# A change to a kernel

A Trainium2 kernel in raw Bass. Each change is traced through the code before it is run; then its result is given, and at the end why.

## The inputs

The reference program's inputs, by name, type and shape:

~~~text
L0_attn_feat_patch: float32 [2, 2048, 256]
L0_attn_ln_w: float32 [256]
L0_attn_ln_b: float32 [256]
L0_attn_in_proj_W: float32 [96, 256]
L0_attn_conv_w: float32 [96, 1, 3]
L0_attn_conv_b: float32 [96]
L0_attn_x_proj_W: float32 [38, 96]
L0_attn_dt_proj_W: float32 [96, 6]
L0_attn_dt_proj_b: float32 [96]
L0_attn_A_log: float32 [96, 16]
L0_attn_D_param: float32 [96]
L0_attn_out_proj_W: float32 [256, 96]
L0_ffn_router_w: float32 [8, 256]
L0_ffn_gate_up_proj: float32 [8, 256, 1024]
L0_ffn_down_proj: float32 [8, 512, 256]
L0_ffn_shared_gate_w: float32 [256, 512]
L0_ffn_shared_up_w: float32 [256, 512]
L0_ffn_shared_down_w: float32 [512, 256]
L0_c: float32 [2, 256]
L0_wmod: float32 [256, 1536]
~~~

## The kernel

This version passes the check below. Parts that the changes do not touch are left out, as marked.

~~~python
import concourse.bass as bass
from concourse import mybir
from contextlib import ExitStack
F32 = mybir.dt.float32
BF16 = mybir.dt.bfloat16
I32 = mybir.dt.int32
ALU = mybir.AluOpType
ACT = mybir.ActivationFunctionType
AX = mybir.AxisListType
P = 128
B, L, D = 2, 2048, 256
DI, NS, RK = 96, 16, 6
E, FF = 8, 512
KD, KF = D // P, FF // P
CH = 512
NC = L // CH
TPC = CH // P
U = B * TPC
NT = B * L // P
# ... lines 20 to 23 left out
RT = NT + E - 1
SR = 3 * B * NS
EW = KD * 2 * FF + KF * D
# ... lines 27 to 29 left out
LAST_SLOTS = FIRST + 3 * (U - 1) + RES + 1
PROJ = {1 + 3 * k: k for k in range(U // 2)}
STATS = 12
CONV, SILU, SPLIT, ABS, LOG_IN, LOG, STEP, STEP_U = 0, 1, 4, 16, 17, 18, 19, 20
ITEM = {2 + 3 * k: k for k in range(5)}
ITEMS = 5
SPLIT_OPS = 7
# ... lines 37 to 43 stand in the diff
        self.eng, self.sem, self.off, self.n = eng, sem, 0, 0
        self.met = None
    def inc(self, ins):
        ins.then_inc(self.sem, 1)
        self.n += 1
        return self.n
    def wait(self, n=None):
        self.eng.wait_ge(self.sem, self.off + (self.n if n is None else n))
        if self.met is not None:
            self.eng.sem_inc(self.met, 1)
    def link(self, ins):
        self.inc(ins)
        self.wait()
# ... lines 57 to 61 left out
def flat(ap):
    return ap.rearrange("p a n -> p (a n)")
def adaln_block(nc, x, lnw, lnb, inW, convw, convb, xW, dtW, dtb, alog, dpar, outW, rW, guW, dnW,
                sgW, suW, sdW, cond, wmod, consts, selc, out):
    ctx = ExitStack()
    with ctx:
        def sb(name, shape, dt=F32):
# ... lines 69 to 76 stand in the diff
        WRh = WR[:, 0:E * EW // 2].bitcast(BF16)
        WRl = WR[:, E * EW // 2:E * EW].bitcast(BF16)
# ... lines 79 to 89 stand in the diff
        aT = sb("aT", [P, 2, 2, KF, P], BF16)
        tmp = sb("tmp", [P, 2, D])
        yb = sb("yb", [P, 2, D])
        h2s = sb("h2s", [P, 2, D])
        st = sb("st", [P, U, 6])
        mv = sb("mv", [P, 2, U, 2])
        rs = sb("rs", [P, 2, U])
        nm = sb("nm", [P, 2, U])
        LG = sb("LG", [P, NT, E])
# ... lines 99 to 107 stand in the diff
            n = 1
            for s in shape:
                n *= s
            ap = WR[:, at[0]:at[0] + n]
            at[0] += n
            if len(shape) == 1:
                return ap
            names = "abcd"[:len(shape)]
            return ap.rearrange(f"p ({' '.join(names)}) -> p {' '.join(names)}",
                                **{k: v for k, v in zip(names, shape)})
        XIN = carve(2, L + 2)
        MODA = carve(B, 3, D)
# ... lines 120 to 141 left out
        spl = carve(2, CH)
# ... lines 143 to 151 left out
        assert at[0] <= E * EW
        at[0] = base_dyn
        z = carve(U, D)
        zT = carve(B, KD, CH)
        cT, scT = carve(KD, B), carve(KD, B)
        cB = carve(KD, B, P)
        assert at[0] <= E * EW
        HF = H[:, TPC:NT // B, :].rearrange("p t d -> p (t d)")
        inR = HF[:, 0:3 * D].rearrange("p (k d) -> p k d", k=3)
        xR = HF[:, 768:768 + 6 * P].rearrange("p (m x d) -> p m x d", m=3, x=2)
        dtR = HF[:, 1536:1536 + 2 * B * RK].rearrange("p (x r) -> p x r", x=2)
        outR = HF[:, 1600:1600 + 3 * KD * P].rearrange("p (k m d) -> p k m d", k=KD, m=3)
# ... lines 164 to 175 stand in the diff
        block = ctx.enter_context(nc.Block())
        def tok(c, u):
            if u < 0:
                c, u = c - 1, u + U
            return (u // TPC) * (NT // B) + c * TPC + u % TPC
        def batch(u):
            return u % U // TPC
        def Rt(c, u):
            return flat(R[:, bass.ds(tok(c, u), 1), :])
        def Ht(c, u):
            return flat(H[:, bass.ds(tok(c, u), 1), :])
# ... lines 187 to 190 left out
        def ww(c, X):
            return flat(H[:, bass.ds(NT // B + c * TPC + X * TPC // 2, TPC // 2), :])
        SLOT = [R[:, b * NT // B:b * NT // B + 2 * TPC, :].rearrange("p t d -> p (t d)") for b in range(B)]
        spill = [nc.dram_tensor(f"spill{b}", [P, 2 * TPC * D], F32, kind="Internal").ap() for b in range(B)]
        LATE = (E - 2) * EW // 2
        STAGES = ((SLOT[0], SLOT[1]),
                  (WR[:, LATE:LATE + KD * 2 * FF], WR[:, LATE + KD * 2 * FF:LATE + EW]),
                  (WR[:, E * EW // 2 + LATE:E * EW // 2 + LATE + KD * 2 * FF],
                   WR[:, E * EW // 2 + LATE + KD * 2 * FF:E * EW]))
        STAGE = [e % 3 for e in range(E - 2)] + [0, 0]
        def raw(e):
# ... lines 202 to 207 stand in the diff
            return W[:, KD * 2 * FF + k * D:KD * 2 * FF + (k + 1) * D]
        SMALL = [0]
        def walk(slot, c, n, slots=NTILE):
            for j in range(slots):
                slot(c, n, j)
        def lead(pro_slot, part):
            for j in range(*((0, 8), (8, 14), (14, PRO_SLOTS))[part]):
# ... lines 215 to 220 stand in the diff
                return None
            return u
        def reused(c, i):
            return not isinstance(c, int) or c >= 1 or i >= 2
        def scanned(c):
            return not isinstance(c, int) or c < NC
        def expert_at(c, j):
            e, r = divmod(j - EXPERTS_FROM, EXPERTS_EVERY)
# ... lines 229 to 238 left out
        def _(sp):
            def small(dst, src):
                sp.dma_start(dst, src).then_inc(S["sm"], 16)
                SMALL[0] += 16
            xv = x.rearrange("b (j p) d -> p b j d", p=P)
            for b in range(B):
                sp.dma_start(R[:, b * NT // B:(b + 1) * NT // B, :], xv[:, b]).then_inc(S["x"], 16)
            sp.dma_start(CST[:, :], consts).then_inc(S["cst"], 16)
            sp.dma_start(SELF[0:SR, :], selc).then_inc(S["cst"], 16)
            sp.dma_start(WM, wmod.rearrange("(k p) n -> p k n", p=P)).then_inc(S["wm"], 16)
            for k in range(KD):
                for b in range(B):
                    sp.dma_start(cT[:, k, b:b + 1], cond[b, k * P:(k + 1) * P].rearrange("(p a) -> p a", a=1)) \
                        .then_inc(S["wm"], 16)
            sp.wait_ge(S["z0"], 1)
# ... lines 254 to 280 left out
            def rows(x_, p0, p1, d0):
# ... lines 282 to 286 left out
                    small(par[p0:p1, x_, 5:6], dpar[d0:d0 + n].rearrange("(p a) -> p a", a=1))
            rows(0, 0, DI, 0)
            rows(0, DI, P, 0)
            rows(1, 0, D1B, D1A)
            rows(1, D1B, P, D1A)
            small(Apar[0:DI, 0:NA], alog)
# ... lines 293 to 300 stand in the diff
                sp.dma_start(wgu(STG, k, 1), suW[k * P:(k + 1) * P, :]).then_inc(S["ws"], 16)
            sp.dma_start(STG[:, KD * 2 * FF:EW].rearrange("p (k n) -> p k n", k=KF),
                         sdW.rearrange("(k p) n -> p k n", p=P)).then_inc(S["ws"], 16)
            sp.wait_ge(S["r3"], 2 * U)
            for b in range(B):
                sp.dma_start(spill[b], SLOT[b]).then_inc(S["spl"], 16)
            sp.wait_ge(S["spl"], 16 * B)
            sp.wait_ge(S["x1"], NT)
            sp.wait_ge(S["st"], NC * NTILE)
            for e in range(E):
                before = [d for d in range(e) if STAGE[d] == STAGE[e]]
                if before:
                    sp.wait_ge(S["wlg"], before[-1] + 1)
                sp.dma_start(raw(e)[0][:, 0:KD * 2 * FF].rearrange("p (k n) -> p k n", k=KD),
                             guW[e].rearrange("(k p) n -> p k n", p=P)).then_inc(landed(e, 0)[0], 16)
                if before:
                    sp.wait_ge(S["wld"], before[-1] + 1)
                sp.dma_start(raw(e)[1][:, 0:KF * D].rearrange("p (k n) -> p k n", k=KF),
                             dnW[e].rearrange("(k p) n -> p k n", p=P)).then_inc(landed(e, 1)[0], 16)
            sp.wait_ge(S["wlg"], E)
# ... lines 321 to 343 stand in the diff
            gp.wait_ge(S["gates"], 1)
            ch.met = S["holdp"]
            b0 = ch.n
            with gp.Fori(0, NC // 2) as c:
                ch.loop(b0, c, 2 * U)
                for u in range(U):
                    gp.wait_ge(S["h1"], c * U + u + 1)
                    gp.sem_inc(S["holdp"], 1)
                    ch.link(nc.gpsimd.tensor_tensor(tmp[:, u % 2, :], Ht(c, u),
                                                    MODA[:, u // TPC, GA, :], ALU.mult))
                    ch.link(nc.gpsimd.tensor_tensor(Rt(c, u), Rt(c, u), tmp[:, u % 2, :], ALU.add))
            ch.end(b0, 2 * U, NC // 2)
            gp.sem_inc(S["r0"], 1)
            def pro_slot(c, n, j):
# ... lines 358 to 361 left out
                if k >= 5 and c is not None:
                    gp.wait_ge(S["st"], c * NTILE + j + 1)
                    gp.sem_inc(S["holdp"], 1)
                src, dst = bc[0:SR, a, :], flat(BsCs[0:SR, bass.ds(n, 1), a, :])
                if k == 0:
                    gp.wait_ge(S["pv"], n * ITEMS + 1 + a)
                    gp.sem_inc(S["holdp"], 1)
# ... lines 369 to 379 left out
                else:
                    T_.tensor_copy(flat(BsCs[2 * q:3 * q, bass.ds(n, 1), a, :]), spl[2 * q:3 * q, 1, :]) \
                        .then_inc(S["bs"], 1)
                    gp.wait_ge(S["bs"], n * 2 + a + 1)
                    gp.sem_inc(S["holdp"], 1)
            def scan_tile(c, i):
                gp.wait_ge(S["sc"], c * NTILE + i + 1)
                gp.wait_ge(S["cs"], c * NTILE + i + 1)
                if reused(c, i):
                    gp.wait_ge(S["y"], c * NTILE + i - 1)
# ... lines 390 to 392 left out
            def ffn_input(f, u):
                q = f * U
                gp.wait_ge(S["n3"], q + u + 1)
                gp.sem_inc(S["holdp"], 1)
                ch.link(nc.gpsimd.tensor_tensor(Ht(f, u), Ht(f, u), MODB[:, batch(u), CB - 3, :], ALU.mult))
                if there(f, u - 2):
                    gp.wait_ge(S["ht"], q + u - 1)
                    gp.sem_inc(S["holdp"], 1)
                nc.gpsimd.tensor_tensor(h2s[:, u % 2, :], Ht(f, u), MODB[:, batch(u), SB - 3, :], ALU.add) \
                    .then_inc(S["h2"], 1)
                gp.wait_ge(S["h2"], q + u + 1)
                gp.sem_inc(S["holdp"], 1)
                nc.gpsimd.tensor_tensor(Ht(f, u), Ht(f, u), MODB[:, batch(u), SB - 3, :], ALU.add) \
                    .then_inc(S["h3"], 1)
            def slot(c, n, j):
# ... lines 408 to 413 left out
                if (e := expert_at(c, j)) is not None:
                    gp.wait_ge(S["wh"], 2 * e + 1)
                    if e >= E - 2:
                        gp.wait_ge(S["wld"], E - 2)
                    lo, hi = e * EW, e * EW + KD * 2 * FF
                    nc.gpsimd.tensor_tensor(WRl[:, lo:hi], raw(e)[0][:, 0:KD * 2 * FF], WRh[:, lo:hi], ALU.subtract) \
                        .then_inc(S["wlg"], 1)
            for part in range(3):
                lead(pro_slot, part)
            walk(slot, 0, 1)
            walk(slot, 1, 2)
            b0, per = ch.n, U + 2 * (SPLIT_OPS - 1)
            with gp.Fori(2, NC - 1) as c:
                ch.loop(b0, c - 2, per)
                walk(slot, c, c + 1)
# ... lines 429 to 448 stand in the diff
            nc.scalar.activation(scT[:, :, :], cT[:, :, :], ACT.Silu).then_inc(S["a0"], 1)
            def root(c, which, rvs, sqs):
                act.wait_ge(S[rvs], c + 1)
                nc.scalar.activation(rs[:, which, :], rs[:, which, :], ACT.Sqrt).then_inc(S[sqs], 1)
            def normed(c, nms):
                act.wait_ge(S[nms], c + 1)
                act.sem_inc(S["holda"], 1)
            def normalise_x(c):
                act.wait_ge(S["nm1"], c * 2 + 2)
                act.sem_inc(S["holda"], 1)
# ... lines 459 to 467 left out
            def front(c):
# ... lines 469 to 476 left out
                act.sem_inc(S["holda"], 1)
# ... lines 478 to 483 left out
            act.wait_ge(S["sm"], SMALL[0])
            nc.scalar.activation(Apar[:, :], Apar[:, :], ACT.Exp).then_inc(S["a0"], 1)
            act.wait_ge(S["m0"], 1)
            act.wait_ge(S["t0"], 1)
# ... lines 488 to 492 left out
            def pro_slot(c, n, j):
                if j == SILU:
                    for X in range(2):
                        act.wait_ge(S["cv"], n * 2 + X + 1)
                        act.sem_inc(S["holda"], 1)
                        nc.scalar.activation(uu(n, X), cv[:, X, :], ACT.Silu, bias=par[:, X, 3:4]).then_inc(S["u"], 1)
                if (k := ITEM.get(j - 1)) is not None:
                    act.wait_ge(S["pi"], n * ITEMS + k + 1)
                    if k < 2:
                        nc.scalar.activation(bc[0:SR, k, :], PS[0:SR, item_bank(c), :], ACT.Copy).then_inc(S["pv"], 1)
                    elif k == 2:
                        nc.scalar.activation(dr[0:B * RK, :], PS[0:B * RK, item_bank(c), :], ACT.Copy).then_inc(S["pv"], 1)
                    else:
                        nc.scalar.activation(vz[:, k - 3, :], PS[:, item_bank(c), :], ACT.Identity, bias=par[:, k - 3, 4:5]) \
                            .then_inc(S["pv"], 1)
                if j == ABS:
                    act.wait_ge(S["pv"], n * ITEMS + ITEMS)
                    for X in range(2):
                        nc.scalar.activation(et[:, X, :], vz[:, X, :], ACT.Abs).then_inc(S["ab"], 1)
                    for X in range(2):
                        act.wait_ge(S["ab"], n * 2 + X + 1)
                        nc.scalar.activation(et[:, X, :], et[:, X, :], ACT.Exp, scale=-1.0).then_inc(S["ex"], 1)
                if j == LOG:
                    for X in range(2):
                        act.wait_ge(S["wl"], n * 2 + X + 1)
                        nc.scalar.activation(cv[:, X, :], cv[:, X, :], ACT.Ln).then_inc(S["sp"], 1)
            def scan_tile(c, i):
# ... lines 520 to 524 left out
                act.sem_inc(S["holda"], 1)
# ... lines 526 to 534 left out
            def ffn_slot(f, j):
                q = f * U
                if (u := tile_at(f, j, HID_HI)) is not None:
                    act.wait_ge(S["atp"], q + u + 1)
                    nc.scalar.activation(flat(aT[:, u % 2, 0, :, :]), PS[:, 6, :], ACT.Copy).then_inc(S["atv"], 1)
                if (u := tile_at(f, j, IN_HI)) is not None:
                    act.wait_ge(S["ht"], q + u + 1)
                    nc.scalar.activation(flat(hT[:, u % 2, 0, :, :]), PS[:, 6, 0:D], ACT.Copy).then_inc(S["htv"], 1)
                if (u := tile_at(f, j, TANH)) is not None:
                    act.wait_ge(S["gg"], q + u + 1)
# ... lines 545 to 555 left out
            def split_expert(e):
                if e >= E - 2:
                    act.wait_ge(S["wlg"], E - 2)
                    act.wait_ge(S["wld"], E - 2)
# ... lines 560 to 562 left out
            def slot(c, n, j):
# ... lines 564 to 573 left out
            act.wait_ge(S["ws"], 16 * (2 * KD + 1))
# ... lines 575 to 577 left out
            act.wait_ge(S["wsl"], 2)
# ... lines 579 to 584 left out
            act.wait_ge(S["s1"], 1)
# ... lines 586 to 588 left out
            for t in range(NT):
                nc.scalar.activation(H[:, t, :], H[:, t, :], ACT.Copy, scale=S1[:, t:t + 1]).then_inc(S["xr"], 1)
            def step5(s, par_):
                if not isinstance(s, int) or s < RT:
                    act.wait_ge(S["ht5"], s + 1)
                    nc.scalar.activation(flat(hT[:, par_, 0, :, :]), PS[:, 2, 0:D], ACT.Copy).then_inc(S["htv5"], 1)
                if not isinstance(s, int) or 1 <= s <= RT:
                    act.wait_ge(S["gu5"], s)
                    nc.scalar.activation(sg[:, 1 - par_, :], PS[:, 4 * (1 - par_), :], ACT.Tanh, scale=0.5) \
                        .then_inc(S["sg5"], 1)
                if not isinstance(s, int) or 2 <= s <= RT + 1:
                    act.wait_ge(S["at5"], s - 1)
                    nc.scalar.activation(flat(aT[:, par_, 0, :, :]), PS[:, 6, :], ACT.Copy).then_inc(S["atv5"], 1)
            for s in range(3):
                step5(s, s % 2)
            with act.Fori(0, (RT - 3) // 2) as k:
                for s in range(2):
# ... lines 606 to 616 stand in the diff
            ch = Chain(v, S["dch"])
            ch.link(V.memset(HF[:, 0:ROWS_END], 0.0))
            ch.link(V.memset(XIN[:, :, :], 0.0))
# ... lines 620 to 626 stand in the diff
                ch.inc(V.bn_stats(stx[:, t, :], R[:, tok(t // U, t % U), :]))
            v.wait_ge(S["a0"], 1)
            V.tensor_copy(cB[:, :, :, :], scT[:, :, :].unsqueeze(3).to_broadcast([P, KD, B, P])).then_inc(S["b0"], 1)
            for t in range(NT):
                ch.wait(n0 + t + 1)
                ch.inc(V.bn_aggr(mvx[:, t, :], stx[:, t, :]))
            ch.wait()
            ch.link(V.tensor_scalar(rsx[:, :], mvx[:, :, 1], EPS, None, ALU.add))
            V.reciprocal(rsx[:, :], rsx[:, :]).then_inc(S["rv1"], 1)
            v.wait_ge(S["cst"], 32)
# ... lines 637 to 653 left out
            def norm_in(c):
                V.tensor_copy(rs[:, 0, :], rsx[:, bass.ds(c * U, U)]).then_inc(S["nm1"], 1)
                V.tensor_copy(nm[:, 0, :], nmx[:, bass.ds(c * U, U)]).then_inc(S["nm1"], 1)
            def modulate(c):
# ... lines 658 to 661 left out
                for u in range(U):
                    ch.wait(n0 + u + 1)
                    V.tensor_tensor(Ht(c, u), Ht(c, u), MODA[:, u // TPC, SA, :], ALU.add).then_inc(S["h1"], 1)
            def stats_h(c):
# ... lines 666 to 668 left out
                if ch.met is not None:
                    v.sem_inc(S["holdv"], 1)
# ... lines 671 to 692 left out
            v.sem_inc(S["mev"], 1)
            modulate(0)
            norm_in(1)
            v.wait_ge(S["t0"], 1)
# ... lines 697 to 712 left out
            v.sem_inc(S["e0"], 1)
# ... lines 714 to 719 left out
            v.sem_inc(S["m1"], 1)
# ... lines 721 to 730 left out
            v.sem_inc(S["gates"], 1)
            stats_h(0)
            ch.met = S["holdv"]
            b0, per = ch.n, 2 * U + 1 + U
# ... lines 735 to 741 left out
            def pro_slot(c, n, j):
                if j in (CONV, CONV + 1):
# ... lines 744 to 747 left out
                    V.scalar_tensor_tensor(cv[:, X, :], XIN[:, X, bass.ds(n * CH + 2, CH)], par[:, X, 2:3],
                                           cv[:, X, :], ALU.mult, ALU.add).then_inc(S["cv"], 1)
                if j == ABS:
                    v.wait_ge(S["pv"], n * ITEMS + ITEMS)
                    for X in range(2):
                        V.tensor_scalar(dl(n, X), vz[:, X, :], 0.0, None, ALU.max).then_inc(S["mx"], 1)
                if j == LOG_IN:
                    for X in range(2):
                        v.wait_ge(S["ex"], n * 2 + X + 1)
                        ch.link(V.tensor_scalar(cv[:, X, :], et[:, X, :], 1.0, None, ALU.add))
                        V.scalar_tensor_tensor(et[:, X, :], cv[:, X, :], -1.0, et[:, X, :], ALU.add, ALU.subtract) \
                            .then_inc(S["wl"], 1)
# ... lines 760 to 775 left out
            def scan_tile(c, i):
# ... lines 777 to 783 left out
                V.tensor_tensor_scan(hs[:, i % 2, :], dA[:, i % 2, :], PS[:, i % 2, :], state[:, i:i + 1],
                                     ALU.mult, ALU.add).then_inc(S["sc"], 1)
                if i == NA:
                    y_out(c, 0)
            def proj_slot(c, f, j):
                if j == 0:
                    y_out(f, 1)
                if (k := proj_in(c, j)) is not None:
                    bank = proj_bank(c, k)
                    v.wait_ge(S["o"], f * U + 2 * k + 2)
                    for u in (2 * k, 2 * k + 1):
                        ch.link(V.tensor_tensor(yb[:, u % 2, :], PS[:, bank, (u % 2) * D:(u % 2 + 1) * D],
                                                MODA[:, u // TPC, GA, :], ALU.mult))
                        V.tensor_tensor(Rt(f, u), Rt(f, u), yb[:, u % 2, :], ALU.add).then_inc(S["x1"], 1)
                if j == STATS:
# ... lines 799 to 802 left out
                    v.sem_inc(S["holdv"], 1)
# ... lines 804 to 807 left out
            def ffn_slot(f, j):
                q = f * U
                if (u := tile_at(f, j, HID_HI)) is not None:
                    v.wait_ge(S["atv"], q + u + 1)
                    V.tensor_tensor(flat(aT[:, u % 2, 1, :, :]), PS[:, 6, :], flat(aT[:, u % 2, 0, :, :]),
                                    ALU.subtract).then_inc(S["atl"], 1)
                if (u := tile_at(f, j, IN_HI)) is not None:
                    v.wait_ge(S["htv"], q + u + 1)
                    V.tensor_tensor(flat(hT[:, u % 2, 1, :, :]), PS[:, 6, 0:D], flat(hT[:, u % 2, 0, :, :]),
                                    ALU.subtract).then_inc(S["htl"], 1)
                if (u := tile_at(f, j, HID)) is not None:
                    v.wait_ge(S["rt"], q + u + 1)
                    V.tensor_copy(flat(LG[:, bass.ds(tok(f, u), 1), :]), PS[:, 7, 0:E]).then_inc(S["lgc"], 1)
# ... lines 821 to 824 left out
                    V.tensor_tensor(av[:, p, :], av[:, p, :], PS[:, 4, :], ALU.mult).then_inc(S["a"], 1)
                if (u := tile_at(f, j, RES)) is not None:
                    v.wait_ge(S["y3"], q + u + 1)
                    ch.link(V.tensor_tensor(tmp[:, u % 2, :], PS[:, 7, D:2 * D], MODB[:, batch(u), GB - 3, :], ALU.mult))
                    V.tensor_tensor(Rt(f, u), Rt(f, u), tmp[:, u % 2, :], ALU.add).then_inc(S["r3"], 1)
            def low_parts(lo, hi, src, n, half):
                V.scalar_tensor_tensor(lo, src, 0.5 if half else 1.0, hi, ALU.mult, ALU.subtract).then_inc(S[n], 1)
            def split_expert(e):
                v.wait_ge(S["wh"], 2 * e + 2)
                if e >= E - 2:
                    v.wait_ge(S["wlg"], E - 2)
                lo, hi = e * EW + KD * 2 * FF, (e + 1) * EW
                low_parts(WRl[:, lo:hi], WRh[:, lo:hi], raw(e)[1][:, 0:KF * D], "wld", True)
            def slot(c, n, j):
# ... lines 839 to 842 left out
                if isinstance(c, int) and c == 0 and j < U * (NC - NC // 2):
                    late, u = NC // 2 + j // U, j % U
                    ch.link(V.tensor_tensor(yb[:, j % 2, :], Ht(late, u), MODA[:, u // TPC, GA, :], ALU.mult))
                    V.tensor_tensor(Rt(late, u), Rt(late, u), yb[:, j % 2, :], ALU.add).then_inc(S["r0l"], 1)
# ... lines 847 to 857 left out
            v.wait_ge(S["wsh"], 2)
# ... lines 859 to 862 left out
            v.wait_ge(S["wsl"], 2)
            walk(slot, 0, 1)
            walk(slot, 1, 2)
            b0 = ch.n
# ... lines 867 to 876 left out
            oh = flat(sg[:, :, :])[:, 0:NT * E].rearrange("p (t e) -> p t e", e=E)
            eq = flat(sg[:, :, :])[:, NT * E:2 * NT * E].rearrange("p (t e) -> p t e", e=E)
            rk = flat(av[:, :, :])[:, 0:NT * E].rearrange("p (t e) -> p t e", e=E)
            cum = flat(av[:, :, :])[:, NT * E:2 * NT * E].rearrange("p (e t) -> p e t", e=E)
            scr = h2s[:, :, :].rearrange("p a d -> p (a d)")
# ... lines 882 to 884 left out
            v.sem_inc(S["s1"], 1)
            mx = yb[:, 0, 0:NT]
# ... lines 887 to 894 left out
            v.sem_inc(S["oh"], 1)
            v.wait_ge(S["rk"], 1)
# ... lines 897 to 904 left out
            nti = yb[:, 0, 64:64 + E]
            ends = yb[:, 0, 80:80 + E]
            offs = yb[:, 0, 96:96 + E]
            ch.link(V.tensor_tensor(cmp_, inc_[:, :, NT - 1:NT].to_broadcast([P, E, NT]), jrow, ALU.is_gt))
            ch.link(V.tensor_reduce(nti, cmp_, axis=AX.X, op=ALU.add))
            ch.link(V.tensor_tensor_scan(ends, one[:, 0:E], nti, 0.0, ALU.mult, ALU.add))
            ch.link(V.tensor_tensor(offs, ends, nti, ALU.subtract))
            ch.link(V.tensor_scalar(offs, offs, float(P), None, ALU.mult))
            ch.link(V.tensor_tensor(inc_, inc_, cum, ALU.subtract))
            ch.link(V.tensor_tensor(inc_, inc_, offs.unsqueeze(2).to_broadcast([P, E, NT]), ALU.add))
            ch.link(V.tensor_tensor(rk, rk, inc_.rearrange("p e t -> p t e"), ALU.add))
# ... lines 916 to 921 stand in the diff
            for e in range(1, E - 1):
                ch.link(V.tensor_scalar(et_, jtile, ends[:, e:e + 1], None, ALU.is_ge))
# ... lines 924 to 929 stand in the diff
                    V.tensor_tensor(flat(hT[:, par_, 1, :, :]), PS[:, 2, 0:D], flat(hT[:, par_, 0, :, :]),
                                    ALU.subtract).then_inc(S["htl5"], 1)
                if not isinstance(s, int) or 1 <= s <= RT:
                    p = 1 - par_
                    v.wait_ge(S["sg5"], s)
                    ch.link(V.scalar_tensor_tensor(av[:, p, :], sg[:, p, :], 1.0, PS[:, 4 * p + 1, :], ALU.add, ALU.mult))
                    V.tensor_tensor(av[:, p, :], av[:, p, :], PS[:, 4 * p, :], ALU.mult).then_inc(S["a5"], 1)
                if not isinstance(s, int) or 2 <= s <= RT + 1:
                    v.wait_ge(S["atv5"], s - 1)
                    V.tensor_tensor(flat(aT[:, par_, 1, :, :]), PS[:, 6, :], flat(aT[:, par_, 0, :, :]),
                                    ALU.subtract).then_inc(S["atl5"], 1)
                if not isinstance(s, int) or s >= 3:
                    q = 1 - par_
                    v.wait_ge(S["y5"], s - 2)
                    if not isinstance(s, int) or s >= 5:
                        v.wait_ge(S[f"ysd{q}"], (s - 3) // 2 * 16 if isinstance(s, int) else ysw[0])
                    V.tensor_copy(yb[:, q, :], PS[:, 3, 0:D]).then_inc(S["yb5"], 1)
            ysw = [None]
            for s in range(5):
                step5(s, s % 2)
            b0 = ch.n
            with v.Fori(0, (RT - 5) // 2) as k:
                ch.loop(b0, k, 2)
                for s in range(2):
                    ysw[0] = k * 16 + 16
                    step5(k * 2 + (5 + s), (5 + s) % 2)
# ... lines 956 to 967 stand in the diff
            pe.wait_ge(S["cst"], 32)
            pe.wait_ge(S["b0"], 1)
            for b in range(B):
                for j in range(3):
                    for k in range(KD):
                        last = T.matmul(PS[:, 3 * b + j, :], cB[:, k, b, :], WM[:, k, j * CH:(j + 1) * CH],
                                        start=(k == 0), stop=(k == KD - 1))
            last.then_inc(S["m0"], 1)
            pe.wait_ge(S["mev"], 1)
            pe.wait_ge(S["sm"], SMALL[0])
            pe.wait_ge(S["z0"], 1)
# ... lines 979 to 992 left out
            for k in range(KD):
                last = T.transpose(PS[:, 5, (2 + k) * P:(2 + k) * P + E], rR[0:E, k * P:(k + 1) * P], ident[0:E, 0:E])
            last.then_inc(S["t0"], 1)
            pe.wait_ge(S["e0"], 1)
            for X, ms in ((0, (0, 1)), (1, (2,))):
                j, n = 0, len(ms) * KD
                for m in ms:
                    for k in range(KD):
                        last = T.matmul(PS[:, 7, X:X + 1], winT[:, m, k, :], lnbc[:, k:k + 1],
                                        start=(j == 0), stop=(j == n - 1))
                        j += 1
            last.then_inc(S["w0"], 1)
            pe.wait_ge(S["m1"], 1)
            def front(c):
                for u in range(U):
                    b, i = u // TPC, u % TPC
                    pe.wait_ge(S["z1"], c * U + u + 1)
                    for k in range(KD):
                        last = T.transpose(PS[:, KD * b + k, i * P:(i + 1) * P], z[:, u, k * P:(k + 1) * P], ident)
                    last.then_inc(S["zt"], 1)
                pe.wait_ge(S["zev"], c * B + B)
                for X, ops in ((0, ((0, 0), (1, 1))), (1, ((2, 1),))):
                    j, n = 0, len(ops) * KD
                    for m, b in ops:
                        for k in range(KD):
                            last = T.matmul(PS[:, 4 + X, :], winT[:, m, k, :], zT[:, b, k, :],
                                            start=(j == 0), stop=(j == n - 1))
                            j += 1
                last.then_inc(S["xin"], 1)
            with pe.Fori(0, NC - 1) as c:
                front(c)
            def pro_slot(c, n, j):
                if (k := ITEM.get(j)) is None:
                    return
                if not isinstance(n, int) or n * ITEMS + k >= 1:
                    pe.wait_ge(S["pv"], n * ITEMS + k)
# ... lines 1029 to 1033 left out
                if k < 3:
# ... lines 1035 to 1037 left out
                    for X in range(2):
                        last = T.matmul(PS[0:r, item_bank(c), :], w[:, X, :], uu(n, X), start=(X == 0), stop=(X == 1))
                else:
                    last = T.matmul(PS[:, item_bank(c), :], wdtT[0:B * RK, k - 3, :], dr[0:B * RK, :], start=True, stop=True)
                last.then_inc(S["pi"], 1)
# ... lines 1043 to 1073 left out
            def proj_pair(c, f, k):
# ... lines 1075 to 1077 left out
                for u in (2 * k, 2 * k + 1):
                    b, i = u // TPC, u % TPC
                    o = PS[:, bank, (u % 2) * D:(u % 2 + 1) * D]
                    if b == 0:
                        last = T.matmul(o, ysb[:, 0, i * P:(i + 1) * P], woutT[:, 0, :], start=True, stop=True)
                    else:
                        T.matmul(o, ysb[:, 0, i * P:(i + 1) * P], woutT[:, 1, :], start=True, stop=False)
                        last = T.matmul(o, ysb[:, 1, i * P:(i + 1) * P], woutT[:, 2, :], start=False, stop=True)
                    last.then_inc(S["o"], 1)
            def proj_slot(c, f, n, j):
                if (k := PROJ.get(j)) is not None:
                    if k == 0:
                        if n is not None:
                            pe.wait_ge(S["pv"], n * ITEMS)
                    elif n is not None:
                        pe.wait_ge(S["pv"], n * ITEMS + k)
# ... lines 1094 to 1098 left out
            def transposes(bank, src, sname):
                for k in range(KD):
                    last = T.transpose(PS[:, bank, k * P:(k + 1) * P], src[:, k * P:(k + 1) * P], ident)
                last.then_inc(S[sname], 1)
            def product(o, n, lhs, wh, wl):
                for k in range(n):
                    T.matmul(o, lhs[:, 0, k, :], wh(k), start=(k == 0), stop=False)
                    T.matmul(o, lhs[:, 0, k, :], wl(k), start=False, stop=False)
                    last = T.matmul(o, lhs[:, 1, k, :], wh(k), start=False, stop=(k == n - 1))
                return last
            def a_transposes(p, sname):
                for k in range(KF):
                    last = T.transpose(PS[:, 6, k * P:(k + 1) * P], av[:, p, k * P:(k + 1) * P], ident)
                last.then_inc(S[sname], 1)
            def router(p):
                for m in range(KD * 4):
                    last = T.matmul(PS[:, 7, 0:E], hT[:, p, m // 2 % 2, m // 4, :], wrp[:, m % 2, m // 4, :],
                                    start=(m == 0), stop=(m == KD * 4 - 1))
                last.then_inc(S["rt"], 1)
            def ffn_slot(c, f, n, j):
                q = f * U
                if (u := tile_at(f, j, IN_T)) is not None:
                    pe.wait_ge(S["h2"], q + u + 1)
                    if there(f, u - 2):
                        pe.wait_ge(S["atl"], q + u - 1)
                    elif there(f, u - 1):
                        pe.wait_ge(S["htl"], q + u)
                    transposes(6, h2s[:, u % 2, :], "ht")
                if (u := tile_at(f, j, UP)) is not None:
                    if n is not None and j - 1 in ITEM:
                        pe.wait_ge(S["pv"], n * ITEMS + ITEM[j - 1] + 1)
# ... lines 1130 to 1138 left out
                if (u := tile_at(f, j, GATE)) is not None:
                    pe.wait_ge(S["htl"], q + u + 1)
                    if there(f, u - 1):
                        pe.wait_ge(S["a"], q + u)
                    product(PS[:, 4, :], KD, hT[:, u % 2], lambda k: wgu(WSh, k, 0), lambda k: wgu(WSl, k, 0)) \
                        .then_inc(S["gg"], 1)
                if (u := tile_at(f, j, HID_T)) is not None:
                    pe.wait_ge(S["a"], q + u + 1)
                    if there(f, u + 1):
                        pe.wait_ge(S["htl"], q + u + 2)
                    else:
                        pe.wait_ge(S["atl"], q + u)
                    a_transposes(u % 2, "atp")
                if (u := tile_at(f, j, DOWN)) is not None:
                    pe.wait_ge(S["atl"], q + u + 1)
# ... lines 1154 to 1159 left out
            def slot(c, n, j):
# ... lines 1161 to 1179 left out
            walk(slot, 0, 1)
            pe.wait_ge(S["wsl"], 2)
            walk(slot, 1, 2)
            with pe.Fori(2, NC - 1) as c:
                walk(slot, c, c + 1)
            walk(slot, NC - 1, None)
            walk(slot, NC, None, LAST_SLOTS)
            pe.wait_ge(S["oh"], 1)
# ... lines 1188 to 1193 stand in the diff
            def part(W, e, lo, n):
                return W[:, bass.ds(e * EW + lo, n)]
            def step5(s, par_, k2):
                if not isinstance(s, int) or s < RT:
                    pe.wait_ge(S[f"xt{par_}"], k2 * 16 + 16)
                    if not isinstance(s, int) or s >= 1:
                        pe.wait_ge(S["htl5"], s)
                    transposes(2, tmp[:, par_, :], "ht5")
                if not isinstance(s, int) or 1 <= s <= RT:
                    p = 1 - par_
                    e = pe.value_load(eidi[0:1, bass.ds(s - 1, 1)], min_val=0, max_val=E - 1)
                    pe.wait_ge(S["htl5"], s)
                    if not isinstance(s, int) or s >= 3:
                        pe.wait_ge(S["a5"], s - 2)
                    for half in range(2):
                        last = product(PS[:, 4 * p + half, :], KD, hT[:, p],
                                       lambda k: part(WRh, e, k * 2 * FF + half * FF, FF),
                                       lambda k: part(WRl, e, k * 2 * FF + half * FF, FF))
                    last.then_inc(S["gu5"], 1)
                if not isinstance(s, int) or 2 <= s <= RT + 1:
                    pe.wait_ge(S["a5"], s - 1)
                    if not isinstance(s, int) or s >= 3:
                        pe.wait_ge(S["atl5"], s - 2)
                    a_transposes(par_, "at5")
                if not isinstance(s, int) or s >= 3:
                    e = pe.value_load(eidi[0:1, bass.ds(s - 3, 1)], min_val=0, max_val=E - 1)
                    pe.wait_ge(S["atl5"], s - 2)
                    if not isinstance(s, int) or s >= 4:
                        pe.wait_ge(S["yb5"], s - 3)
                    product(PS[:, 3, 0:D], KF, aT[:, 1 - par_], lambda k: part(WRh, e, KD * 2 * FF + k * D, D),
                            lambda k: part(WRl, e, KD * 2 * FF + k * D, D)).then_inc(S["y5"], 1)
# ... lines 1225 to 1229 left out
            for s in range(RT - 1, RT + 3):
                step5(s, s % 2, s // 2)
_INS = ["L0_attn_feat_patch", "L0_attn_ln_w", "L0_attn_ln_b", "L0_attn_in_proj_W", "L0_attn_conv_w", "L0_attn_conv_b",
        "L0_attn_x_proj_W", "L0_attn_dt_proj_W", "L0_attn_dt_proj_b", "L0_attn_A_log", "L0_attn_D_param",
        "L0_attn_out_proj_W", "L0_ffn_router_w", "L0_ffn_gate_up_proj", "L0_ffn_down_proj", "L0_ffn_shared_gate_w",
        "L0_ffn_shared_up_w", "L0_ffn_shared_down_w", "L0_c", "L0_wmod"]
def _consts():
    import numpy as np
    ident = np.eye(P, dtype=np.float32)
# ... lines 1239 to 1245 stand in the diff
        sel[:, 1, n, n, DI:P] = 1
    for m in range(NB):
        sel[:, 1, m, NA + m, 0:D1B] = 1
        sel[:, 1, m + NB, NA + m, D1B:P] = 1
    return np.ascontiguousarray(cst), sel.reshape(SR, NTILE * P)
def kernel(**inputs):
    import numpy as np
# ... lines 1253 to 1255 left out
    arrays = {f"in_{n}": np.ascontiguousarray(inputs[n]) for n in _INS}
# ... lines 1257 to 1262 left out
~~~

## The check

Each version is built for the chip and then run in the instruction-level simulator with its race detector on. The run must end, and the outputs must be finite and agree with the reference within bounds. A version can fail by a data race, a semaphore race, a deadlock, NaN or inf, wrong values, a read of memory that it has not written, or a refusal by the build. The simulator fills memory that was never written with NaN and refuses most reads of bytes that still belong to an earlier tile.

## Change 1, to the kernel above

~~~diff
--- before.py
+++ after.py
@@ -37,7 +37,9 @@
 PRO_SLOTS = STEP_U + 1
 assert NTILE == 3 * U
 EXPERTS_FROM, EXPERTS_EVERY = 5, 3
-GS = 8
+GT = 4
+NG = NT // GT
+ON_POOL = (1, 4)
 SA, CA, GA, SB, CB, GB = range(6)
 class Chain:
     def __init__(self, eng, sem):
@@ -69,8 +71,8 @@
             return ctx.enter_context(nc.sbuf_tensor(name, shape, dt))
         def sem(name):
             return ctx.enter_context(nc.semaphore(name))
-        xs = nc.dram_tensor("xs_sorted", [RT * P, D], F32, kind="Internal").ap()
-        ys = nc.dram_tensor("ys_sorted", [RT * P, D], F32, kind="Internal").ap()
+        xs = nc.dram_tensor("xs", [NT * P, D], F32, kind="Internal").ap()
+        ys = nc.dram_tensor("ys", [(NT + 1) * P, D], F32, kind="Internal").ap()
         R = sb("R", [P, NT, D])
         H = sb("H", [P, NT, D])
         WR = sb("WR", [P, E * EW])
@@ -79,11 +81,16 @@
         WSh = sb("WSh", [P, EW], BF16)
         WSl = sb("WSl", [P, EW], BF16)
         MODB = sb("MODB", [P, B, 3, D])
-        CST = sb("CST", [P, 2 * P + E * NT + RT])
+        CST = sb("CST", [P, 3 * P + E * NT + RT + NT + 2])
         ident = CST[:, 0:P]
         ltri = CST[:, P:2 * P]
         jrow = CST[:, 2 * P:2 * P + E * NT].rearrange("p (e j) -> p e j", e=E)
         jtile = CST[:, 2 * P + E * NT:2 * P + E * NT + RT]
+        CST2 = CST[:, 2 * P + E * NT + RT:]
+        jcol = CST2[:, 0:P]
+        jtok = CST2[:, P:P + NT]
+        prow = CST2[:, P + NT:P + NT + 1]
+        trash = CST2[:, P + NT + 1:P + NT + 2]
         hT = sb("hT", [P, 2, 2, KD, P], BF16)
         sg = sb("sg", [P, 2, FF])
         av = sb("av", [P, 2, FF])
@@ -99,9 +106,12 @@
         wrT = sb("wrT", [P, KD, E])
         wrp = sb("wrp", [P, 2, KD, E], BF16)
         posi = sb("posi", [P, NT], I32)
+        ptile = sb("ptile", [P, NT], I32)
+        prowi = sb("prowi", [P, NT], I32)
+        idin = sb("idin", [P, RT], I32)
+        idout = sb("idout", [P, RT], I32)
         eidi = sb("eidi", [P, RT], I32)
         S1 = sb("S1", [P, NT])
-        zero = sb("zero", [P, D])
         one = sb("one", [P, P])
         at = [0]
         def carve(*shape):
@@ -164,12 +174,12 @@
         rR = HF[:, 2368:2368 + D]
         ROWS_END = 2368 + D
         PS = ctx.enter_context(nc.psum_tensor("PS", [P, 8, CH], F32))
-        names = ("z0 r0l mev gates ex wl ab rt holda holdv holdp x sm wt wm cst ws wr xsz "
+        names = ("z0 xsd ids hot tk finp r0l mev gates ex wl ab rt holda holdv holdp x sm wt wm cst ws wr xsz "
                  "d0 dch ach pch a0 t0 e0 w0 b0 m0 m1 "
                  "rv1 sq1 nm1 n1 h1 rv2 sq2 nm2 z1 zt zev xin xev "
                  "cv u dbc drr zz sp r1 dlt bs bb cb da cs sc g st y ye o x1 r0 "
                  "rv3 sq3 nm3 n3 h2 h3 ht htv gu sgs a atp atv y3 r3 lgc "
-                 "oh rk pos s1 xr scd xt0 xt1 ht5 htv5 gu5 sg5 a5 at5 atv5 y5 yb5 ysd0 ysd1 fin od").split() + [f"gt{i}" for i in range(GS)] + "pi pv mx gg atl htl atl5 htl5 st00 st01 st10 st11 st20 st21 wh wlg wld wsh wsl spl rld".split()
+                 "oh rk pos s1 xr scd xt0 xt1 ht5 htv5 gu5 sg5 a5 at5 atv5 y5 yb5 ysd0 ysd1 fin od").split() + [f"gt{i}" for i in range(NG)] + "pi pv mx gg atl htl atl5 htl5 st00 st01 st10 st11 st20 st21 wh wlg wld wsh wsl spl rld".split()
         S = {n: sem("s_" + n) for n in names}
         WM = H[:, NT - KD * 3 * 2:NT, :].rearrange("p (k t) d -> p k (t d)", k=KD)
         SELF = WR[:, base_dyn:base_dyn + NTILE * P]
@@ -202,6 +212,10 @@
             return STAGES[STAGE[e]]
         def landed(e, part):
             return S[f"st{STAGE[e]}{part}"], 16 * STAGE[:e + 1].count(STAGE[e])
+        hot_tile = WSl[:, 0:NT * 2 * RT].rearrange("p (t m r) -> p t m r", t=NT, m=2)
+        IN_WSH = EW // P
+        hot_rows = ((0, WSh[:, :].rearrange("p (t r) -> p t r", r=P)),
+                    (IN_WSH, aT[:, :, :, :, :].rearrange("p a b k r -> p (a b k) r")[:, 0:NT - IN_WSH, :]))
         def wgu(W, k, half):
             return W[:, k * 2 * FF + half * FF:k * 2 * FF + (half + 1) * FF]
         def wdn(W, k):
@@ -215,6 +229,14 @@
                 pro_slot(None, 0, j)
         def item_bank(c):
             return 5 if c is not None else 6
+        def last_sum(eng, ops, ch, groups, done):
+            eng.wait_ge(S["rld"], 16 * B)
+            for g in groups:
+                eng.wait_ge(S[f"gt{g}"], 16)
+                b, rows = g * GT * B // NT, slice(g * GT, (g + 1) * GT)
+                gb = MODB[:, b:b + 1, GB - 3, :].to_broadcast([P, GT, D])
+                ch.link(ops.tensor_tensor(H[:, rows, :], H[:, rows, :], gb, ALU.mult))
+                ops.tensor_tensor(R[:, rows, :], R[:, rows, :], H[:, rows, :], ALU.add).then_inc(S[done], 1)
         def tile_at(f, j, after):
             u, r = divmod(j - FIRST - after, 3)
             if r != 0 or u >= U or not there(f, u):
@@ -293,8 +315,6 @@
             small(Apar[DI:P, 0:NA], alog[0:D1A, :])
             small(Apar[0:D1B, NA:NTILE], alog[D1A:DI, 0:NB])
             small(Apar[D1B:P, NA:NTILE], alog[D1A:DI, NB:NS])
-            for t in range(RT):
-                sp.dma_start(xs[t * P:(t + 1) * P, :], zero[:, :]).then_inc(S["xsz"], 16)
             sp.wait_ge(S["xev"], 2 * NC)
             for k in range(KD):
                 sp.dma_start(wgu(STG, k, 0), sgW[k * P:(k + 1) * P, :]).then_inc(S["ws"], 16)
@@ -321,23 +341,16 @@
             sp.wait_ge(S["wld"], E)
             for b in range(B):
                 sp.dma_start(SLOT[b], spill[b]).then_inc(S["rld"], 16)
-            sp.wait_ge(S["scd"], 16 * NT)
-            def load(t, slot):
-                sp.dma_start(tmp[:, slot, :], xs[bass.ds(t * P, P), :]).then_inc(S[f"xt{slot}"], 16)
-            def store(t, slot):
-                sp.wait_ge(S["yb5"], t + 1)
-                sp.dma_start(ys[bass.ds(t * P, P), :], yb[:, slot, :]).then_inc(S[f"ysd{slot}"], 16)
-            for t in range(5):
-                if t >= 2:
-                    sp.wait_ge(S["ht5"], t - 1)
-                load(t, t % 2)
-            with sp.Fori(0, (RT - 5) // 2) as k:
-                for s in range(2):
-                    sp.wait_ge(S["ht5"], k * 2 + (4 + s))
-                    load(k * 2 + (5 + s), (5 + s) % 2)
-                    store(k * 2 + s, s)
-            for t in range(RT - 5, RT):
-                store(t, t % 2)
+            def group(dram, g):
+                return dram[g * GT * P:(g + 1) * GT * P, :].rearrange("(t p) d -> p t d", p=P)
+            for g in range(NG):
+                sp.wait_ge(S["xr"], (g + 1) * GT)
+                sp.dma_start(group(xs, g), H[:, g * GT:(g + 1) * GT, :]).then_inc(S["xsd"], 16)
+            sp.wait_ge(S["xsd"], 16 * NG)
+            sp.wait_ge(S["ysd0"], 16 * ((RT + 1) // 2))
+            sp.wait_ge(S["ysd1"], 16 * (RT // 2))
+            for g in range(NG):
+                sp.dma_start(H[:, g * GT:(g + 1) * GT, :], group(ys, g)).then_inc(S[f"gt{g}"], 16)
         @block.gpsimd
         def _(gp):
             ch = Chain(gp, S["pch"])
@@ -429,20 +442,25 @@
             ch.end(b0, per, NC - 3)
             walk(slot, NC - 1, None)
             walk(slot, NC, None, LAST_SLOTS)
-            gp.wait_ge(S["pos"], 1)
-            gp.wait_ge(S["xsz"], 16 * RT)
-            for t in range(NT):
-                gp.wait_ge(S["xr"], t + 1)
-                gp.indirect_dma_start(out=xs[:, :], out_offset=bass.IndirectOffsetOnAxis(ap=posi[:, t:t + 1], axis=0),
-                                      in_=H[:, t, :], in_offset=None).then_inc(S["scd"], 16)
-            gp.wait_ge(S["ysd0"], 16 * ((RT + 1) // 2))
-            gp.wait_ge(S["ysd1"], 16 * (RT // 2))
-            for t in range(NT):
-                if t >= GS:
-                    gp.wait_ge(S[f"gt{t % GS}"], 16 * (t // GS))
-                gp.indirect_dma_start(out=H[:, t, :], out_offset=None, in_=ys[:, :],
-                                      in_offset=bass.IndirectOffsetOnAxis(ap=posi[:, t:t + 1], axis=0)) \
-                    .then_inc(S[f"gt{t % GS}"], 16)
+            gp.wait_ge(S["ids"], 1)
+            gp.wait_ge(S["xsd"], 16 * NG)
+            def gather(t):
+                gp.indirect_dma_start(out=tmp[:, t % 2, :], out_offset=None, in_=xs[:, :],
+                                      in_offset=bass.IndirectOffsetOnAxis(ap=idin[:, t:t + 1], axis=0)) \
+                    .then_inc(S[f"xt{t % 2}"], 16)
+            def scatter(t):
+                gp.wait_ge(S["yb5"], t + 1)
+                gp.indirect_dma_start(out=ys[:, :], out_offset=bass.IndirectOffsetOnAxis(ap=idout[:, t:t + 1], axis=0),
+                                      in_=yb[:, t % 2, :], in_offset=None).then_inc(S[f"ysd{t % 2}"], 16)
+            for t in range(RT):
+                if t >= 2:
+                    gp.wait_ge(S["ht5"], t - 1)
+                gather(t)
+                if t >= 5:
+                    scatter(t - 5)
+            for t in range(RT - 5, RT):
+                scatter(t)
+            last_sum(gp, nc.gpsimd, ch, ON_POOL, "finp")
         @block.scalar
         def _(act):
             act.wait_ge(S["wm"], 16 * 5)
@@ -606,11 +624,16 @@
                     step5(k * 2 + (3 + s), (3 + s) % 2)
             for s in range(RT, RT + 3):
                 step5(s, s % 2)
-            for t in range(NT):
-                act.wait_ge(S["fin"], t + 1)
-                act.dma_start(out[t // (NT // B), (t % (NT // B)) * P:(t % (NT // B) + 1) * P, :], R[:, t, :]) \
-                    .then_inc(S["od"], 16)
-            act.wait_ge(S["od"], 16 * NT)
+            for g in range(NG):
+                on_pool = sum(h in ON_POOL for h in range(g + 1))
+                if g in ON_POOL:
+                    act.wait_ge(S["finp"], on_pool)
+                else:
+                    act.wait_ge(S["fin"], g + 1 - on_pool)
+                b, l = divmod(g * GT * P, L)
+                act.dma_start(out[b, l:l + GT * P, :].rearrange("(t p) d -> p t d", p=P),
+                              R[:, g * GT:(g + 1) * GT, :]).then_inc(S["od"], 16)
+            act.wait_ge(S["od"], 16 * NG)
         @block.vector
         def _(v):
             V = nc.vector
@@ -620,7 +643,7 @@
             ch.inc(V.memset(state[:, :], 0.0))
             ch.inc(V.memset(one[:, :], 1.0))
             ch.link(V.memset(par[:, :, :], 0.0))
-            V.memset(zero[:, :], 0.0).then_inc(S["z0"], 1)
+            v.sem_inc(S["z0"], 1)
             v.wait_ge(S["x"], 16 * B)
             n0 = ch.n
             for t in range(NT):
@@ -916,6 +939,20 @@
             ch.link(V.tensor_tensor(rk, rk, oh, ALU.mult))
             ch.link(V.tensor_reduce(mx, rk, axis=AX.X, op=ALU.add))
             ch.link(V.tensor_copy(posi[:, :], mx))
+            ch.inc(V.tensor_scalar(ptile[:, :], posi[:, :], 7, None, ALU.logical_shift_right))
+            ch.link(V.tensor_scalar(prowi[:, :], posi[:, :], P - 1, None, ALU.bitwise_and))
+            tl, row = tmp[:, 0, 0:NT], tmp[:, 1, 0:NT]
+            ch.inc(V.tensor_copy(tl, ptile[:, :]))
+            ch.link(V.tensor_copy(row, prowi[:, :]))
+            ch.link(V.tensor_tensor(hot_tile[:, :, 1, :], tl.unsqueeze(2).to_broadcast([P, NT, RT]),
+                                    jtile.unsqueeze(1).to_broadcast([P, NT, RT]), ALU.is_equal))
+            ch.link(V.tensor_tensor(hot_tile[:, :, 0, :], hot_tile[:, :, 1, :],
+                                    jtok.unsqueeze(2).to_broadcast([P, NT, RT]), ALU.mult))
+            ch.link(V.tensor_scalar(hot_tile[:, :, 1, :], hot_tile[:, :, 1, :], prow, None, ALU.mult))
+            for t0, hot in hot_rows:
+                n = hot.shape[1]
+                V.tensor_tensor(hot, row[:, t0:t0 + n].unsqueeze(2).to_broadcast([P, n, P]),
+                                jcol.unsqueeze(1).to_broadcast([P, n, P]), ALU.is_equal).then_inc(S["hot"], 1)
             ef = yb[:, 1, 0:RT]
             et_ = yb[:, 1, 64:64 + RT]
             ch.link(V.tensor_scalar(ef, jtile, ends[:, 0:1], None, ALU.is_ge))
@@ -924,6 +961,16 @@
                 ch.link(V.tensor_tensor(ef, ef, et_, ALU.add))
             ch.link(V.tensor_copy(eidi[:, :], ef))
             v.sem_inc(S["pos"], 1)
+            v.wait_ge(S["tk"], 1)
+            who, flag, place = scr[:, 0:2 * RT], scr[:, 128:128 + RT], scr[:, 192:192 + RT]
+            ch.link(V.tensor_copy(who, PS[:, 2, 0:2 * RT]))
+            ch.inc(V.tensor_scalar(flag, who[:, 0:RT], 0.0, trash, ALU.is_equal, ALU.mult))
+            ch.link(V.scalar_tensor_tensor(place, who[:, 0:RT], float(P), who[:, RT:2 * RT], ALU.mult, ALU.add))
+            ch.inc(V.scalar_tensor_tensor(flag, place, float(-P), flag, ALU.add, ALU.add))
+            ch.link(V.tensor_scalar(place, place, float(-P), 0.0, ALU.add, ALU.max))
+            ch.inc(V.tensor_copy(idin[:, :], place))
+            ch.link(V.tensor_copy(idout[:, :], flag))
+            v.sem_inc(S["ids"], 1)
             def step5(s, par_):
                 if not isinstance(s, int) or s < RT:
                     v.wait_ge(S["htv5"], s + 1)
@@ -956,12 +1003,7 @@
             ch.end(b0, 2, (RT - 5) // 2)
             for s in range(RT, RT + 3):
                 step5(s, s % 2)
-            v.wait_ge(S["rld"], 16 * B)
-            b0 = ch.n
-            for t in range(NT):
-                v.wait_ge(S[f"gt{t % GS}"], 16 * (t // GS + 1))
-                ch.link(V.tensor_tensor(H[:, t, :], H[:, t, :], MODB[:, t // (NT // B), GB - 3, :], ALU.mult))
-                V.tensor_tensor(R[:, t, :], R[:, t, :], H[:, t, :], ALU.add).then_inc(S["fin"], 1)
+            last_sum(v, V, ch, [g for g in range(NG) if g not in ON_POOL], "fin")
         @block.tensor
         def _(pe):
             T = nc.tensor
@@ -1188,6 +1230,13 @@
             oh = flat(sg[:, :, :])[:, 0:NT * E]
             T.matmul(PS[:, 0, 0:NT * E], ltri, oh, start=True, stop=True)
             T.matmul(PS[:, 1, 0:NT * E], one[:, :], oh, start=True, stop=True).then_inc(S["rk"], 1)
+            for t0, hot in hot_rows:
+                pe.wait_ge(S["hot"], 1 + (t0 > 0))
+                for i in range(hot.shape[1]):
+                    t = t0 + i
+                    last = T.matmul(PS[:, 2, 0:2 * RT], hot[:, i, :], hot_tile[:, t, :, :].rearrange("p m r -> p (m r)"),
+                                    start=(t == 0), stop=(t == NT - 1))
+            last.then_inc(S["tk"], 1)
             pe.wait_ge(S["pos"], 1)
             pe.wait_ge(S["wlg"], E)
             pe.wait_ge(S["wld"], E)
@@ -1239,7 +1288,10 @@
     ltri = np.triu(np.ones((P, P), np.float32), 1)
     jrow = np.broadcast_to(np.tile(np.arange(NT, dtype=np.float32) * P, E), (P, E * NT))
     jtile = np.broadcast_to(np.arange(RT, dtype=np.float32), (P, RT))
-    cst = np.concatenate([ident, ltri, jrow, jtile], 1)
+    jcol = np.broadcast_to(np.arange(P, dtype=np.float32), (P, P))
+    jtok = np.broadcast_to(np.arange(1, NT + 1, dtype=np.float32), (P, NT))
+    prow = np.arange(P, dtype=np.float32).reshape(P, 1)
+    cst = np.concatenate([ident, ltri, jrow, jtile, jcol, jtok, prow, prow + NT * P + P], 1)
     sel = np.zeros((3, B, NS, NTILE, P), np.float32)
     for n in range(NA):
         sel[:, 0, n, n, 0:DI] = 1
~~~

### Trace

1. Hunks in order.
- Constants: GT=4, NG=32/4=8, ON_POOL=(1,4).
- DRAM: xs shrinks to 4096 rows in token order; ys has 33*128=4224 rows.
- CST widens from 551 to 713 columns (jcol, jtok, prow, trash).
- New ptile, prowi, idin, idout; `zero` removed.
- Semaphores xsd, ids, hot, tk, finp added; gt0..gt7 kept.
- hot_tile overlays WSl; hot_rows overlay WSh and aT.
- `last_sum` is shared by gp and v.
- sp: zero stores of xs removed; it now stores H to xs and loads ys to H in groups.
- gp: gathers to tmp, scatters from yb, then sums groups 1 and 4.
- act: output in 8 groups.
- v: z0 becomes a `sem_inc`; the one-hot build and id arithmetic are new.
- PE: 32 matmuls into bank 2.
- Host: constants extended.

2. Space. Added: CST 162*4=648 B, ptile and prowi 256 B, idin and idout 312 B, in all 1216 B; removed: zero, 1024 B. Growth is 192 B. The printed tensors after the change sum to WR 98304 + R,H 65536 + WSh,WSl 12288 + MODB 6144 + CST 2852 + hT 2048 + sg,av 8192 + aT 4096 + tmp,yb,h2s 6144 + st..nm 448 + LG 1024 + wrT,wrp 128 + index tensors 852 + S1 128 + one 512 = 208696 B, against about 208 KiB usable on the Trainium skill's SBUF page. That leaves about 4,100 B for allocations in left-out lines. Those are not visible, but only 192 B are new.

3. Constants. Host columns are 128+128+256+39+128+32+1+1=713, equal to `3 * P + E * NT + RT + NT + 2`=384+256+39+34=713. `trash` holds 4224+p. v waits `S["cst"], 32` long before it uses these columns.

4. z0. Could it fire before the memsets land? `ch.link(V.memset(par...))` waits for the whole chain count, which includes state and one; the sequencer's `sem_inc` comes after that wait. The removed memset wrote only `zero`, whose printed reader was the deleted xs loop.

5. Overlays. hot_tile needs 32*78=2496 of 3072 columns. WSh gives 24 blocks of 128, and aT has 16, of which 8 are used. Is PE still reading shared weights or aT when v overwrites them? At RES v waits `S["y3"]` through the last tile, and the DOWN product carries y3; matmuls complete in program order per the Trainium skill, so earlier GATE and UP products are also done. ScalarE's last aT write is covered by v's wait on atv. Later, act writes aT after at5, which PE raises after the hot matmuls.

6. One-hot arithmetic. ptile=posi>>7 and prowi=posi&127 on int32 are in raw-bit mode, exact. `ch.inc` followed by `ch.link` waits for both. tl and row in tmp are linked before use. Values up to 32 and 127 are exact in bf16. For token t*128+p, out[row, tile] accumulates t+1 in m=0 and p in m=1, one nonzero term each. Then place=(t+1)*128+p, and minus 128 gives t*128+p. A vacant row gives idin=max(-128,0)=0 and idout=-128+4224+p=4096+p. All indices lie inside xs and ys. The flag update and the place rewrite form a write after read on VectorE with no wait between them; the true reads are linked.

7. PE handshake. v raises hot once per operation, in order; PE waits 1 for t=0..23 and 2 for t=24..31, then raises tk. v raises pos before it waits tk, and PE waits pos after tk, so no cycle forms. Bank 2 gets start at t=0 and stop at t=31. v reads `PS[:, 2, 0:2 * RT]` after tk; PE's next write there is step 0's transpose, which waits xt0, hence the gather, hence ids, hence that read. Earlier readers of bank 2 stand partly in left-out lines.

8. tmp reuse. Gather 0 writes tmp[:,0], while the hot operations read row from tmp[:,1] and signal only hot. The chain hot=2 → PE → tk → v → ids → gp orders both.

9. xs. sp waits xr 4(g+1) for each group; gp waits xsd 128, the complete total of eight DMAs, so partial increments cannot satisfy it. Every one of 4096 rows is written, so removing the zero fill exposes no unwritten row.

10. Gather loop. t=0,1 are free; t=2 waits ht5≥1, and t=20 waits 19, so the transpose of t-2 has finished with its slot. Only one gather per xt semaphore is in flight. gather(5) waits ht5≥4, then scatter(0) waits yb5≥1, raised at v step 3. v step 5 waits ysd0≥16, already obtainable. t=38 issues scatter(33); the tail issues 34..38. Counts: ysd0 gets 20 increments of 16, ysd1 19, which matches sp's waits.

11. Scatter overlap. Could two scatters write the same ys row? Real tokens have one place each. Vacant rows of different tiles share 4096+p. scatter(t+1) waits yb5≥t+2; v's writing of yb for t+1 waits only the scatter of t-1. Scatter t and t+1 are therefore unordered, and the Trainium skill's DMA page states that issuing on one queue orders no writes. Wholly vacant last tiles, such as 37 and 38 when fewer than 38 are filled, would both write 4096..4223. Those bytes are never read: sp loads `group(ys, g)` for g≤7, rows below 4096. Values cannot be harmed. The earlier passing text also left scatters to `xs[:, :]` mutually unordered, though with disjoint rows, so whole-view accounting evidently does not condemn unordered scatters; whether actual repeated rows are compared is not shown. This stays open as a possible B.

12. Final sums. sp loads ys into H after xsd, ysd0 and ysd1. Group g uses b=g//4, giving `[P,4,256]` broadcast operands in SBUF, legal on Pool and Vector. The product is linked before the add. Pool takes 1 and 4, Vector 0,2,3,5,6,7, on disjoint rows; both wait rld 32. act waits fin 1, finp 1, fin 2, fin 3, finp 2, fin 4, 5, 6: each matches that engine's order. `divmod(g*512,2048)` addresses out correctly.

13. Weighing. Waits, slots, bounds and values close. The riskiest access is the shared trash tile of ys: its contents are harmless because the loads stop at row 4095, but its writes are not ordered. The other notable risk, gathering into tmp over live rows, is closed by `v.wait_ge(S["tk"], 1)` before ids. A pass is expected, with the trash-row overlap as the chief danger.

Verdict before the run: it passes the check (chance of passing: 66 in 100).

### Result

The version failed with a data race.

~~~text
RaceCondition: Single-core race (core 0)
WRITE(ys) without proper synchronization with prior op WRITE(ys) that updates s_ysd0 to 64, but this WRITE only waited on s_ysd0 >= 48. Both are SDMA packets (numbered per (queue, engine) ring, over the whole run, in the order their producers registered them): prior is packet #18 on SWDGE queue 0 (qPoolDynamic) engine 8; current is packet #20 on SWDGE queue 0 (qPoolDynamic) engine 8: same ring (engine 8), but no packet from #18 up to (not including) #20 carries DMB or WB, and a bit on the later packet itself orders nothing before it. Remedy: DMB or WB on the earlier packet (or one between them [cut]
Prior Instruction I-1529 :  PL DMACopy out=[dt.float32@ys_set:[[256, 4224], [1, 256]]] in=[dt.float32@yb_set:[[512, 128], [1, 256]], dt.int32@idout_set+6:[[39, 128], [1, 1]], R[Pool_last_index_1527]] queue=qPoolDynamic mode=Copy oob_is_err=True cce_op=AluOpType.bypass single_packet=False ant_dge_precooked=False  update:S[s_ysd0]+=16
Current Instruction I-1537 :  PL DMACopy out=[dt.float32@ys_set:[[256, 4224], [1, 256]]] in=[dt.float32@yb_set+256:[[512, 128], [1, 256]], dt.int32@idout_set+7:[[39, 128], [1, 1]], R[Pool_last_index_1535]] queue=qPoolDynamic mode=Copy oob_is_err=True cce_op=AluOpType.bypass single_packet=False ant_dge_precooked=False  update:S[s_ysd1]+=16
~~~

## Trying a fix

Step 11 already holds the fault. I-1529 is `scatter(6)`, taking `s_ysd0` to 64; I-1537 is `scatter(7)`, ordered only behind `s_ysd0 >= 48`, hence `scatter(4)`. Vacant rows share `4096+p`. Each scatter must wait for its predecessor's full completion; waiting inside `scatter` covers loop and tail.

~~~diff
--- before.py
+++ after.py
@@ -451,4 +451,6 @@
             def scatter(t):
                 gp.wait_ge(S["yb5"], t + 1)
+                if t >= 1:
+                    gp.wait_ge(S[f"ysd{(t - 1) % 2}"], 16 * ((t + 1) // 2))
                 gp.indirect_dma_start(out=ys[:, :], out_offset=bass.IndirectOffsetOnAxis(ap=idout[:, t:t + 1], axis=0),
                                       in_=yb[:, t % 2, :], in_offset=None).then_inc(S[f"ysd{t % 2}"], 16)
~~~

For scatter 7 the new wait is `ysd0 >= 64`, the complete count through scatter 6; induction orders all 39 scatters. The next increment on that semaphore is issued after the wait, so no partial completion is mistaken. The predecessor is already issued and needs nothing later, so no deadlock is added. No memory is added. The remaining risk is a fault in the group loads or final sums, which the stopped run may not have reached. Chance of passing: 85 in 100.

The patched version passed the check.

The run confirms that ordering each scatter behind the one before removes the race, though the patched version was not run on a chip. The patch cures the fault and gives up the overlap of consecutive scatters. "Each scatter must wait for its predecessor's full completion" is too strong: separate trash rows per tile, with a taller `ys` and a per-tile offset in `flag`, would also separate the writes.

## Why change 1 failed

Being on one queue does not order two writes to the same bytes; a wait on the first one's completion semaphore does, as the Trainium skill's DMA page states. Before the change, `ys` took plain stores of distinct tiles.

On a chip the outputs would not suffer: `group(ys, g)` for g up to 7 loads only rows 0 to 4095, so the contested bytes are never read. Only the checker objects (not run on a chip).

The trace in hindsight. Step 11 reached the place but only left it open. Step 13 then said that the waits close, which is false for these scatters, and weighed harmless values rather than the check, which forbids two unordered writes to the same bytes whether or not anyone reads them.

Step 11 also drew comfort from the old scatters to `xs`, whose rows were disjoint. That likely explains why those passed and protects nothing here.

Step 11 rightly held that vacant rows of different tiles share the trash rows, and that scatters t and t+1 are unordered. How often that happens could be counted: 39 * 128 = 4992 rows for 4096 tokens leaves 896 vacant rows on 128 trash rows, seven writers per row on average. Up to 39 tiles can be in use (31 full and eight partly filled); whenever at most 38 are, tile 38 is wholly vacant, and tile 37 has vacancies too unless the last expert in use fills it exactly. Scatters two or more apart were already ordered, through the wait of `yb` on `ysd0` or `ysd1`, so only neighbours could race, as 6 and 7 did.

To carry over. When a change sends padding rows of several indirect scatters to one shared dummy region, check that any two scatters that can write the same dummy row are ordered by a wait on the earlier one's full completion, directly or through other waits, or give them separate dummy rows. Never-read bytes spare the output, but this checker still reports the overlapping unordered writes.
